# A change to a kernel

A Trainium2 kernel in raw Bass. Each change is traced through the code before it is run; then its result is given, and at the end why.

## The inputs

From the reference program:

~~~python
kernel_name = 'mk_hybrid_d1_jaxref_r8_bd9ab5'
~~~

The reference program's inputs, by name, type and shape:

~~~text
L0_attn_a_x: float32 [4, 1024, 256]
L0_attn_a_lora_start_indices: int32 [4]
L0_attn_a_Wq: float32 [256, 256]
L0_attn_a_Aq: float32 [4, 16, 256]
L0_attn_a_Bq: float32 [4, 256, 16]
L0_attn_a_Wk: float32 [256, 256]
L0_attn_a_Ak: float32 [4, 16, 256]
L0_attn_a_Bk: float32 [4, 256, 16]
L0_attn_a_Wv: float32 [256, 256]
L0_attn_a_Av: float32 [4, 16, 256]
L0_attn_a_Bv: float32 [4, 256, 16]
L0_attn_a_Wo: float32 [256, 256]
L0_attn_a_Ao: float32 [4, 16, 256]
L0_attn_a_Bo: float32 [4, 256, 16]
L0_attn_b_w_in: float32 [256, 1288]
L0_attn_b_conv_w: float32 [768, 4]
L0_attn_b_conv_b: float32 [768]
L0_attn_b_dt_bias: float32 [8]
L0_attn_b_A_log: float32 [8]
L0_attn_b_D: float32 [8]
L0_attn_b_norm_w: float32 [512]
L0_attn_b_w_out: float32 [512, 256]
L0_ffn_Wr: float32 [256, 4]
L0_ffn_br: float32 [4]
L0_ffn_Wg: float32 [4, 256, 1024]
L0_ffn_Wu: float32 [4, 256, 1024]
L0_ffn_Wd: float32 [4, 1024, 256]
~~~

## The kernel

This version passes the check below. Parts that the changes do not touch are left out, as marked.

~~~python
from contextlib import ExitStack
import numpy as np
import concourse.bass as bass
from concourse import mybir
F32 = mybir.dt.float32
F32R = mybir.dt.float32r
BF16 = mybir.dt.bfloat16
I32 = mybir.dt.int32
U32 = mybir.dt.uint32
ALU = mybir.AluOpType
ACT = mybir.ActivationFunctionType
AX = mybir.AxisListType.X
P = 128
BATCH, SEQ, D = 4, 1024, 256
DT = D // P
T = SEQ // P
NT = BATCH * T
HEADS, DH = 16, 16
GROUP = 4
GROUPS = HEADS // GROUP
ADAPTERS, RANK = 4, 16
EXPERTS, FF = 4, 1024
SLOTS = NT + EXPERTS - 1
# ... lines 24 to 28 left out
class Semaphores:
    def __init__(self, nc, ctx):
        self.nc, self.ctx, self.held = nc, ctx, {}
    def __call__(self, name):
        if name not in self.held:
            self.held[name] = self.ctx.enter_context(self.nc.semaphore(name))
# ... lines 35 to 45 left out
    def __call__(self, ins, wait=True):
# ... lines 47 to 53 left out
    step(nc.vector.memset(var_eps, 0.0), wait=False)
# ... lines 55 to 59 left out
def attention(nc, X, C, A):
    HALF = T // 2
    UNITS = BATCH * GROUPS
    BUFS = 5
    RING = 7
    BANKS = 4
# ... lines 66 to 71 left out
    NC = len(CHUNKS)
    TOTAL = 2 * UNITS * NC
# ... lines 74 to 81 left out
    def issued_after(N):
        return CUTS[N + 1]
# ... lines 84 to 87 left out
    def cut(at):
        whole = int(at)
        return min(TOTAL, 2 * NC * whole + sum(x <= at - whole for x in chunk_at) // 2 * 2)
    CUTS = [cut(1 + LEAD)] + [cut(1 + U + LEAD + core_at[n]) for U in range(UNITS) for n in range(CORE)]
    def max_piece_after(p):
        N = next(N for N in range(-1, UNITS * CORE) if issued_after(N) >= (p + 1) * NC)
        return N + 2
    MAX_AT = {}
    for p in range(2, 2 * UNITS):
        MAX_AT.setdefault(max_piece_after(p), []).append(p)
    LORA_AT, XT_AT, OUT_AT, QK_AT, V_AT, LORA_O_AT = (1, 4, 9), (6, 7, 12, 13), (15, 17, 19, 21), (2, 8, 14, 20), (2, 8, 14, 20), 11
    def pieces_after(U, n):
        b, s = U // GROUPS, U % GROUPS
        found = [("max", p) for p in MAX_AT.get(U * CORE + n, [])]
        if s == 0 and b + 1 < BATCH and n in LORA_AT:
            found.append(("lora", b + 1, LORA_AT.index(n)))
        if s == 0 and b + 1 < BATCH and n in XT_AT:
            found.append(("xt", b + 1, XT_AT.index(n)))
        if s == 0 and b >= 1 and n in OUT_AT:
            found.append(("out", b - 1, OUT_AT.index(n)))
        if s % 2 == 1 and b + 1 < BATCH and n in QK_AT:
            found.append(("qk", 2 * b + 2 + s // 2, QK_AT.index(n)))
        if s == 2 and b + 1 < BATCH and n in V_AT:
            found.append(("v", b + 1, V_AT.index(n)))
# ... lines 112 to 114 left out
    EARLY = ([("lora", 0, m) for m in range(2)] + [("xt", 0, i) for i in range(4)] + [("qk", 0, i) for i in range(4)] +
             [("lora", 0, m) for m in (2, 3)] + [("v", 0, i) for i in range(4)])
    AMID = {9: ("qk", 1, 0), 17: ("qk", 1, 1), 25: ("qk", 1, 2), 29: ("max", 0), 33: ("qk", 1, 3), 55: ("max", 1)}
    LATE = [("out", BATCH - 1, i) for i in range(4)]
    entries = list(EARLY)
    for k in range(CUTS[0]):
        entries.append(("chunk", k))
        if k in AMID:
            entries.append(AMID[k])
    for U in range(UNITS):
        for n in range(CORE):
            N = U * CORE + n
            entries += [("chunk", k) for k in range(issued_after(N - 1), issued_after(N))]
            entries += pieces_after(U, n)
    entries += LATE
    BANK = {e: i % BANKS for i, e in enumerate(entries)}
    BY_DVE = [e for e in entries if e[0] in ("lora", "out")]
    BY_ACT = [e for e in entries if e[0] in ("xt", "qk", "v", "max")]
    PIECES = [e for e in entries if e[0] != "chunk"]
# ... lines 134 to 139 left out
    BEFORE = {e: entries[i - BANKS] for i, e in enumerate(entries) if i >= BANKS}
    assert len(BANK) == len(entries)
    with ExitStack() as held, ExitStack() as ctx:
        sems = Semaphores(nc, held)
        def sb(name, shape, dt=F32):
            return ctx.enter_context(nc.sbuf_tensor("a_" + name, shape, dt))
        def sem(name):
            return sems("a_" + name)
        ps_e = ctx.enter_context(nc.psum_tensor("a_ps_e", [P, HEAD_BANKS, 512], F32))
        ps_m = ctx.enter_context(nc.psum_tensor("a_ps_m", [P, BANKS, 512], F32))
        ps_a = ctx.enter_context(nc.psum_tensor("a_ps_a", [P, 512], F32))
# ... lines 151 to 161 left out
        a_cat = sb("a_cat", [64, 4, D])
        low_and_less = sb("low_and_less", [P, 4, D])
        a_sel = low_and_less[0:64]
        w_t = sb("w_t", [P, 4, DT, D])
        b_t = sb("b_t", [64, 4, D])
        w_eff = sb("w_eff", [P, DT, 4, D])
# ... lines 168 to 174 left out
        xn = sb("xn", [P, HALF, D])
# ... lines 176 to 178 left out
        high = sb("high", [P, 2, 512])
        low = sb("low", [P, 2, 512])
        q_st = sb("q_st", [P, BUFS, SEQ], F32R)
        k_st = sb("k_st", [P, BUFS, SEQ], F32R)
        vals = sb("vals", [P, 2, T, (HEADS + 1) * 17])
        peak = sb("peak", [P, 2, 2, T, 2])
        less = sb("less", [P, 2, 2 * T])
        less_t = low_and_less[64:64 + 2 * T, 0].rearrange("p (a q) -> p a q", a=2)
        stats = C["stats"]
        scr = [nc.dram_tensor(f"a_scr_{n}", (2, HEADS // 2, 4, DH, SEQ), F32, kind="Internal").ap() for n in "qk"]
        sums_d = nc.dram_tensor("a_sums", (2, 2, 2, GROUP, 512), F32, kind="Internal").ap()
        inverse_d = nc.dram_tensor("a_inverse", (2, 2, 2 * GROUP, 512), F32, kind="Internal").ap()
# ... lines 191 to 201 left out
        pair_in = [C["sems"](f"rows_pair{i}") for i in range(BUFS)]
        rows_in = [C["sems"](f"rows_top{i}") for i in range(BUFS)]
        score_ps, chunk_max, less_ready = sem("score_ps"), sem("chunk_max"), sem("less_ready")
# ... lines 205 to 214 left out
        def parts(blk, i):
            if blk == 0 and i >= 2:
                return first_high[:, i % 2], first_low[:, i % 2]
            return high[:, i % 2], low[:, i % 2]
        def keep(eng, blk, i):
            eng.wait_ge(low_ready, 4 * blk + i + 1)
            n, half = i % 2, i // 2
            to = scr[n][blk % 2, :, :, :, half * 512:(half + 1) * 512]
            hi, lo = parts(blk, i)
            for c, part in enumerate(((hi, hi, None, lo), (hi, lo, None, hi))[n]):
                if part is not None:
                    eng.dma_start(to[:, c], part).then_inc(scr_out[i % 2], 16)
        block = ctx.enter_context(nc.Block())
        @block.sync
        def _(sp):
            x = A["x"]
            for m, name in enumerate("qkvo"):
                sp.dma_start(w_nat[:, m], A["W" + name].rearrange("(t p) d -> p t d", p=P)).then_inc(w_in, 16)
# ... lines 233 to 235 left out
            for m, name in enumerate("qkvo"):
                for t in range(2):
                    sp.dma_start(b_nat[:, m, t], A["B" + name][:, t * P:(t + 1) * P, :].rearrange("e p r -> p e r")
                                 ).then_inc(b_in, 16)
            sp.wait_ge(scr_ready, 2)
            for n in range(2):
                for par in range(2):
                    for half in range(2):
                        sp.dma_start(scr[n][par, :, 2, :, half * 512:(half + 1) * 512],
                                     high[:, n]).then_inc(scr_filled, 16)
# ... lines 246 to 251 left out
            def put_rows(p):
                sp.wait_ge(piece_act, ACT_NO["max", p] + 1)
                for r in range(2):
                    sp.dma_start(q_st[64 * r + 32:64 * r + 33, p % BUFS, :].bitcast(F32), less_t[r * T:(r + 1) * T, p % 2, :]).then_inc(rows_in[p % BUFS], 16)
            def collect(U, c):
                sp.wait_ge(acc_sb, 2 * U + c + 1)
                b, g = U // GROUPS, U % GROUPS
# ... lines 259 to 270 left out
                sp.dma_start(sums[:, c], sums_d[B % 2, c].rearrange("a u (k q) -> (a u k) q", q=32)
                             ).then_inc(sums_in[c], 16)
            def store_inverse(B, c):
                sp.wait_ge(inverted, 2 * B + c + 1)
                sp.dma_start(inverse_d[B % 2, c].rearrange("u (k q) -> (u k) q", q=32), sums[:, c]
                             ).then_inc(inverse_out[c], 16)
            def spread_inverse(B, c):
                sp.wait_ge(inverse_out[c], 16 * (B + 1))
                if B >= 1:
                    sp.wait_ge(normed, 2 * B - 1 + c)
                sp.dma_start(den[:, c], inverse_d[B % 2, c].unsqueeze(1).to_broadcast([2 * GROUP, DH, 512])
                             ).then_inc(den_in[c], 16)
            for i in range(4):
                swap(0, i)
            for i in (0, 2):
                keep(sp, 0, i)
            sp.wait_ge(pair_in[0], 32)
            for b in range(1, BATCH):
                sp.dma_start(X[:, b * T:(b + 1) * T], x[:, b * T:(b + 1) * T]).then_inc(x_in[b], 16)
            for i in range(3):
                swap(1, i)
            keep(sp, 1, 0)
            put_rows(0)
            swap(1, 3)
            for i in (1, 2):
                keep(sp, 1, i)
            put_rows(1)
            keep(sp, 1, 3)
            for U in range(UNITS):
                b, g = U // GROUPS, U % GROUPS
                more = b + 1 < BATCH
                for n in range(CORE):
                    for p in MAX_AT.get(U * CORE + n, []):
                        put_rows(p)
                    if U >= 1 and n == 2:
                        collect(U - 1, 1)
                    if U >= 2 and U % 2 == 0 and n == 4:
                        gather_sums(U - 1, 1)
                    if U >= 2 and U % 2 == 0 and n == 8:
                        store_inverse(U // 2 - 1, 1)
                    if U >= 2 and U % 2 == 0 and n == 10:
                        spread_inverse(U // 2 - 1, 1)
                    if g % 2 == 1 and more and n in (3, 9, 15, 21):
# ... lines 314 to 321 stand in the diff
                        gather_sums(U, 0)
                    if n == 18 and U % 2 == 1:
                        store_inverse(U // 2, 0)
                    if n == 20 and U % 2 == 1:
                        spread_inverse(U // 2, 0)
            collect(UNITS - 1, 1)
            gather_sums(UNITS - 1, 1)
            store_inverse(UNITS // 2 - 1, 1)
            spread_inverse(UNITS // 2 - 1, 1)
            sp.wait_ge(normed, UNITS)
        @block.vector
        def _(dve):
            step = Steps(dve, dve_step)
            step(nc.vector.memset(causal[:, 0:512 - P], 0.0))
            step(nc.vector.tensor_copy(causal[:, 512 - P:], C["neg"][:, 0]))
            dve.wait_ge(tables_in, 16 * 5)
            step(nc.vector.tensor_copy(starts[:], starts_i[:]))
            step(nc.vector.memset(picked[:], 0.0))
            for b in range(BATCH):
                step(nc.vector.tensor_scalar(picked[:, 0, 0:ADAPTERS], starts[:], float(b), None, ALU.is_le))
                step(nc.vector.tensor_reduce(picked[:, 1, 0:1], picked[:, 0, 0:ADAPTERS], AX, ALU.add))
                step(nc.vector.tensor_scalar(picked[:, 2, 0:1], picked[:, 1, 0:1], -1.0, 0.0, ALU.add, ALU.max))
                step(nc.vector.tensor_scalar(picked[:, 3, b:b + 1], picked[:, 2, 0:1], C["adapter"][0:64, :], None,
                                             ALU.is_equal))
            dve.sem_inc(picked_ready, 1)
            def row_moments(b, t):
                if t == 0:
                    dve.wait_ge(x_in[b], 32 if b == 0 else 16)
                step(nc.vector.bn_stats(stats[:, b * T + t], X[:, b * T + t]), wait=False)
            def moments(b):
                dve.wait_ge(dve_step, step.n)
                for t in range(b * T, (b + 1) * T):
                    step(nc.vector.bn_aggr(mean_var[:, t], stats[:, t]), wait=t + 1 == (b + 1) * T)
                nc.vector.tensor_scalar(var_eps[:, b * T:(b + 1) * T], mean_var[:, b * T:(b + 1) * T, 1], LN_EPS, None,
                                        ALU.add).then_inc(var_ready, 1)
            def norm(b, t):
                if t == 0:
                    dve.wait_ge(rstd_ready, b + 1)
                if t == 0 and b >= 1:
                    dve.wait_ge(piece_ps, PIECE_NO["xt", b - 1, 3] + 1)
                if t == HALF:
                    dve.wait_ge(piece_ps, PIECE_NO["xt", b, 1] + 1)
                nc.vector.tensor_scalar(xn[:, t % HALF], X[:, b * T + t], mean_var[:, b * T + t, 0:1],
                                        rstd[:, b * T + t:b * T + t + 1], ALU.subtract, ALU.mult).then_inc(xn_ready, 1)
            def merge(b, m):
# ... lines 367 to 370 left out
                nc.vector.tensor_tensor(w_eff[:, :, m, :], w_t[:, m], ps_m[:, BANK[e]].rearrange("p (t o) -> p t o", t=DT),
                                        ALU.add).then_inc(piece_dve, 1)
            def add_out(b, i):
# ... lines 374 to 376 left out
                nc.vector.tensor_tensor(to, to, ps_m[:, BANK[e]].rearrange("p (t d) -> p t d", t=2), ALU.add
                                        ).then_inc(piece_dve, 1)
            def maxima(k0, k1):
                for k in range(k0, k1):
                    p, (i, c, r) = k // NC, CHUNKS[k % NC]
                    bank, w = BANK["chunk", k], width(k)
                    dve.wait_ge(score_ps, k + 1)
                    if c == i // HALF:
                        nc.vector.tensor_tensor_reduce(ps_m[:, bank, 0:w], ps_m[:, bank, 0:w], causal[:, 512 - w:], 1.0,
                                                       MASKED, ALU.add, ALU.max, peak[:, p % 2, r, i, c:c + 1]
                                                       ).then_inc(chunk_max, 1)
                    else:
                        nc.vector.tensor_reduce(peak[:, p % 2, r, i, c:c + 1], ps_m[:, bank, 0:w], AX, ALU.max
                                                ).then_inc(chunk_max, 1)
                    if k % NC == NC - 1:
                        fold(p)
            def fold(p):
                at = peak[:, p % 2]
                dve.wait_ge(chunk_max, (p + 1) * NC)
# ... lines 396 to 398 left out
                nc.vector.tensor_scalar(less[:, p % 2].rearrange("p (r t) -> p r t", r=2), at[:, :, :, 0], -1.0, None,
# ... lines 400 to 433 left out
            for U in range(UNITS):
                b, g = U // GROUPS, U % GROUPS
                more = b + 1 < BATCH
                for n in range(CORE):
                    N = U * CORE + n
                    maxima(issued_after(N - 1), issued_after(N))
                    if g == 0 and more and n in LORA_AT:
                        merge(b + 1, LORA_AT.index(n))
                    if g == 2 and b >= 1 and n == LORA_O_AT:
                        merge(b, 3)
                    if g == 0 and b >= 1 and n in OUT_AT:
                        add_out(b - 1, OUT_AT.index(n))
                    if g == 0 and more and n in (2, 3, 8, 10):
                        t = 2 * (2, 3, 8, 10).index(n)
# ... lines 448 to 457 left out
            invert(UNITS // 2 - 1, 1)
# ... lines 459 to 462 left out
        def _(pool):
            nc.gpsimd.memset(high[:, 0], 0.0).then_inc(scr_ready, 1)
            nc.gpsimd.memset(high[:, 1], 1.0).then_inc(scr_ready, 1)
# ... lines 466 to 469 left out
            def select(b, m):
                if b >= 1:
                    pool.wait_ge(piece_ps, PIECE_NO["lora", b - 1, m] + 1)
                nc.gpsimd.tensor_tensor(a_sel[:, m], a_cat[:, m], picked[:, 3, b:b + 1].to_broadcast([64, D]), ALU.mult
# ... lines 474 to 488 left out
                hi, lo = parts(blk, i)
                nc.gpsimd.tensor_tensor(lo, raw[:, i], hi, ALU.subtract).then_inc(low_ready, 1)
            def load(p):
                blk = p // 4
                for k in range(2):
                    pool.wait_ge(scr_out[k], 96 * (blk + 1))
                if p == 0:
                    pool.wait_ge(scr_filled, 16 * 8)
                if p >= BUFS:
                    pool.wait_ge(shifted_ps, ((p - BUFS) // 2 + 1) * 2 * CORE)
                for n, to in enumerate((q_st, k_st)):
                    pool.dma_start(to[:, p % BUFS, :],
                                   scr[n][blk % 2, 2 * (p % 4):2 * (p % 4) + 2].rearrange("h c d q -> (h c d) q")
                                   ).then_inc(pair_in[p % BUFS], 16)
            def mask(U, n):
                M = U * CORE + n
                pool.wait_ge(exp_done, 2 * M + 2)
                q0 = begin(n // 2)
                tile = probs[:, M % RING, :, q0:q0 + P]
                nc.gpsimd.affine_select(tile, tile, [[0, 2], [1, P]], ALU.is_ge, 0.0, base=0, channel_multiplier=-1
                                        ).then_inc(masked, 1)
            def scale(B, c):
                pool.wait_ge(den_in[c], 16 * (B + 1))
                pool.wait_ge(out_in[c], 64 * (2 * B + 2))
                k = B % 2
                nc.gpsimd.tensor_tensor(out_t[:, k, c * 512:(c + 1) * 512], out_t[:, k, c * 512:(c + 1) * 512], den[:, c],
                                        ALU.mult).then_inc(normed, 1)
            inverse_std(0)
            pool.wait_ge(picked_ready, 1)
            for m in range(4):
                select(0, m)
            for i in range(4):
                remainder(0, i)
            for p in range(4):
                load(p)
            pool.wait_ge(rope_in, 16)
            for m in range(3):
                select(1, m)
            for i in range(4):
                for part in range(3):
                    rotate(1, i, part)
                if i >= 1:
                    remainder(1, i - 1)
# ... lines 532 to 539 stand in the diff
                for n in range(CORE):
                    if DIAG[n // 2]:
                        mask(U, n)
                    if g % 2 == 1 and more and n in ROPE_AT:
                        i, part = ROPE_AT[n]
                        if part < 3:
                            rotate(2 * b + 2 + g // 2, i, part)
                        else:
                            remainder(2 * b + 2 + g // 2, i)
                    if g % 2 == 0 and U >= 2 and (U - 1) // GROUPS + 1 < BATCH and n in ROPE_THEN:
                        blk, (i, part) = (U - 1) // GROUPS * 2 + 2 + (U - 1) % GROUPS // 2, ROPE_THEN[n]
                        if part < 3:
                            rotate(blk, i, part)
                        else:
                            remainder(blk, i)
                    if n == 0 and U >= 1 and U + 1 < UNITS:
                        load(2 * (U + 1) + 1)
                    if n == 14 and U + 2 < UNITS:
                        load(2 * (U + 2))
                    if g == 1 and b + 2 < BATCH and n == 22:
                        inverse_std(b + 2)
                    if g == 3 and b + 2 < BATCH and n in (10, 11, 12):
                        select(b + 2, n - 10)
                    if g == 2 and b >= 1 and n == 8:
                        select(b, 3)
                    if U % 2 == 1 and n == 23:
                        scale(U // 2, 0)
                    if U >= 2 and U % 2 == 0 and n == 13:
                        scale(U // 2 - 1, 1)
            scale(UNITS // 2 - 1, 1)
        @block.scalar
        def _(act):
            def evacuate(e):
                act.wait_ge(piece_ps, PIECE_NO[e] + 1)
                what, k, i = e[0], e[1], e[-1]
                bank = ps_m[:, BANK[e]]
                if what == "xt":
                    if k >= 1 and i == 0:
                        act.wait_ge(piece_ps, max(PIECE_NO["qk", 2 * k - 1, 3], PIECE_NO["v", k - 1, 3]) + 1)
                    nc.scalar.copy(x_t[:, i % 2, i // 2 * 512:i // 2 * 512 + 512], bank).then_inc(piece_act, 1)
                elif what == "qk":
                    if k >= 1:
                        act.wait_ge(low_ready, 4 * (k - 1) + i + 1)
                    nc.scalar.copy(raw[:, i], bank).then_inc(piece_act, 1)
                elif what == "v":
                    if k >= 2 and i == 0:
                        act.wait_ge(pv_done, (k - 1) * GROUPS * NS)
# ... lines 587 to 590 left out
                else:
                    if k >= 2:
                        act.wait_ge(rows_in[(k - 2) % BUFS], 32 * ((k - 2) // BUFS + 1))
# ... lines 594 to 607 left out
            def exponential(U, n):
                N = U * CORE + n
                if N >= RING:
                    act.wait_ge(pv_done, (N - RING) // 2 + 1)
                q0 = begin(n // 2)
                for r in range(2):
                    act.wait_ge(shifted_ps, 2 * N + r + 1)
                    nc.scalar.activation(probs[:, N % RING, r, q0:], ps_e[:, (2 * N + r) % HEAD_BANKS, q0:], ACT.Exp,
                                         scale=DH ** -0.5).then_inc(exp_done, 1)
            act.dma_start(starts_i[:], A["starts"].rearrange("(a n) -> a n", a=1).to_broadcast([64, ADAPTERS])
                          ).then_inc(tables_in, 16)
            for m, name in enumerate("qkvo"):
                act.dma_start(a_cat[:, m], A["A" + name].rearrange("e r d -> (e r) d")).then_inc(tables_in, 16)
            for m in range(4):
                act.wait_ge(wt_ps, m + 1)
                nc.scalar.copy(w_t[:, m], ps_e[:, m % HEAD_BANKS, :].rearrange("p (t d) -> p t d", t=DT)).then_inc(wt_sb, 1)
            act.dma_start(rope[:], A["rope"]).then_inc(rope_in, 16)
            for m in range(4):
                act.wait_ge(wt_ps, 5 + m)
                nc.scalar.copy(b_t[:, m], ps_e[0:64, (4 + m) % HEAD_BANKS, 0:D]).then_inc(wt_sb, 1)
            for e in EARLY:
                if e == ("v", 0, 0):
                    for i in range(4):
                        round_high(0, i)
                    for i in (1, 3):
                        keep(act, 0, i)
                if e in ACT_NO:
                    evacuate(e)
            for k in range(CUTS[0]):
                if k in AMID:
                    evacuate(AMID[k])
                if k in (25, 33, 41, 49):
                    round_high(1, (25, 33, 41, 49).index(k))
            for U in range(UNITS):
                b, g = U // GROUPS, U % GROUPS
                more = b + 1 < BATCH
                for n in range(CORE):
                    exponential(U, n)
                    for e in pieces_after(U, n):
                        if e in ACT_NO:
                            evacuate(e)
                    if U >= 1 and n == 2:
                        take_sums(U - 1, 1)
                    if n == 10:
# ... lines 652 to 658 stand in the diff
        def _(pe):
            ident = C["ident"]
            pe.wait_ge(w_in, 16 * 4)
            for m in range(4):
                if m >= HEAD_BANKS:
                    pe.wait_ge(wt_sb, m - HEAD_BANKS + 1)
                for d in range(DT):
                    for o in range(2):
                        last = nc.tensor.transpose(ps_e[:, m % HEAD_BANKS, d * D + o * P:d * D + o * P + P],
                                                   w_nat[:, m, o, d * P:(d + 1) * P], ident)
                last.then_inc(wt_ps, 1)
            pe.wait_ge(b_in, 16 * 8)
            for m in range(4):
                pe.wait_ge(wt_sb, 4 + m - HEAD_BANKS + 1)
                for o in range(2):
                    last = nc.tensor.transpose(ps_e[0:64, (4 + m) % HEAD_BANKS, o * P:(o + 1) * P],
                                               b_nat[:, m, o].rearrange("p e r -> p (e r)"), ident)
                last.then_inc(wt_ps, 1)
            def bank_of(e):
                if e in BEFORE:
                    old = BEFORE[e]
                    if old[0] == "chunk":
                        pe.wait_ge(chunk_max, old[1] + 1)
                    elif old in ACT_NO:
                        pe.wait_ge(piece_act, ACT_NO[old] + 1)
                    else:
                        pe.wait_ge(piece_dve, DVE_NO[old] + 1)
                return ps_m[:, BANK[e]]
            def low_rank(b, m):
                bank = bank_of(("lora", b, m))
                pe.wait_ge(selected, SELECT_NO[b, m] + 1)
                if b == 0:
                    pe.wait_ge(wt_sb, 5 + m)
                for d in range(DT):
                    last = nc.tensor.matmul(bank[:, d * D:(d + 1) * D], a_sel[:, m, d * P:(d + 1) * P], b_t[:, m],
                                            start=(d == 0), stop=(d == DT - 1), skip_group_check=True)
                last.then_inc(piece_ps, 1)
            def turn_x(b, i):
                bank = bank_of(("xt", b, i))
                d, half = i % 2, i // 2
                pe.wait_ge(xn_ready, b * T + half * HALF + HALF)
                for t in range(HALF):
                    last = nc.tensor.transpose(bank[:, t * P:(t + 1) * P], xn[:, t, d * P:(d + 1) * P], ident)
                last.then_inc(piece_ps, 1)
# ... lines 703 to 711 left out
            def values(b, i):
# ... lines 713 to 715 left out
                for t in range(2):
                    for d in range(DT):
                        last = nc.tensor.matmul(bank[:, t * D:(t + 1) * D], x_t[:, d, (2 * i + t) * P:(2 * i + t + 1) * P],
                                                w_eff[:, d, 2], start=(d == 0), stop=(d == DT - 1))
                last.then_inc(piece_ps, 1)
            def project_out(b, i):
# ... lines 722 to 724 left out
                for t in range(2):
                    for d in range(DT):
                        last = nc.tensor.matmul(bank[:, t * D:(t + 1) * D],
# ... lines 728 to 730 left out
            def turn_less(p):
                bank = bank_of(("max", p))
                pe.wait_ge(less_ready, p + 1)
                nc.tensor.transpose(bank[0:2 * T, 0:P], less[:, p % 2], ident).then_inc(piece_ps, 1)
# ... lines 735 to 739 left out
                elif e[0] == "qk":
                    project(e[1], e[2])
                elif e[0] == "v":
                    values(e[1], e[2])
                elif e[0] == "out":
                    project_out(e[1], e[2])
                else:
                    turn_less(e[1])
            def scores(k):
                p, (i, c, _) = k // NC, CHUNKS[k % NC]
                banks = [bank_of(("chunk", k + r)) for r in range(2)]
                if k % NC == 0:
                    pe.wait_ge(pair_in[p % BUFS], 32 * (p // BUFS + 1))
                w = width(k)
                for r in range(2):
                    nc.tensor.matmul(banks[r][:, 0:w], q_st[rows(r), p % BUFS, i * P:(i + 1) * P],
                                     k_st[rows(r), p % BUFS, 512 * c:512 * c + w], start=True, stop=True
                                     ).then_inc(score_ps, 1)
            def shifted(U, n):
                N, p = U * CORE + n, 2 * U + n % 2
                c, j = STEPS[n // 2]
                q0 = begin(n // 2)
                if n < 2:
                    pe.wait_ge(rows_in[p % BUFS], 32 * (p // BUFS + 1))
                if N >= 1:
                    pe.wait_ge(exp_done, max(2 * N + 2 - HEAD_BANKS, 1))
                for r in range(2):
                    nc.tensor.matmul(ps_e[:, (2 * N + r) % HEAD_BANKS, q0:], k_st[rows(r), p % BUFS, j * P:(j + 1) * P],
                                     q_st[rows(r), p % BUFS, 512 * c + q0:512 * (c + 1)], start=True, stop=True
                                     ).then_inc(shifted_ps, 1)
            def weigh(U, m):
                c, j = STEPS[m]
                b, g = U // GROUPS, U % GROUPS
                pe.wait_ge(exp_done, 2 * (U * CORE + 2 * m + 2))
                pe.wait_ge(masked, 2 * (U * sum(DIAG) + sum(DIAG[:m + 1])))
                if m == 0 and g == 0:
                    pe.wait_ge(piece_act, ACT_NO["v", b, 3] + 1)
                if j == 0 and (U, m) != (0, 0):
                    pe.wait_ge(acc_sb, 2 * U + c)
                q0 = begin(m)
                for u in range(GROUP):
                    h = g * GROUP + u
                    last = nc.tensor.matmul(ps_a[32 * u:32 * u + 32, q0:], vals[:, b % 2, j, 17 * h:17 * h + 32],
# ... lines 783 to 788 stand in the diff
                scores(k)
                if k + 1 in AMID:
                    piece(AMID[k + 1])
            for U in range(UNITS):
                for n in range(CORE):
                    N = U * CORE + n
                    shifted(U, n)
                    for k in range(issued_after(N - 1), issued_after(N), 2):
                        scores(k)
                    for e in pieces_after(U, n):
# ... lines 799 to 804 stand in the diff
                piece(e)
        ctx.close()
        sems.clear("a_")
def routed_ffn(nc, X, C, F, name):
    FT = FF // P
    HALVES = 2
    PER = NT // HALVES
    XE = 4
    MARKS = 3
    with ExitStack() as held, ExitStack() as ctx:
        sems = Semaphores(nc, held)
        def sb(n, shape, dt=F32):
            return ctx.enter_context(nc.sbuf_tensor(name + n, shape, dt))
        def sem(n):
            return sems(name + n)
        ps_g = ctx.enter_context(nc.psum_tensor(name + "ps_g", [P, 2, 512], F32))
        ps_u = ctx.enter_context(nc.psum_tensor(name + "ps_u", [P, 2, 512], F32))
        ps_h = ctx.enter_context(nc.psum_tensor(name + "ps_h", [P, 2, 512], F32))
        ps_x = ctx.enter_context(nc.psum_tensor(name + "ps_x", [P, 512], F32))
        ps_y = ctx.enter_context(nc.psum_tensor(name + "ps_y", [P, 512], F32))
        w_gu = sb("w_gu", [P, EXPERTS, DT, 2, FF])
        w_hi = sb("w_hi", [P, EXPERTS, DT, 2 * FF], F32R)
        w_d = sb("w_d", [P, EXPERTS, FT, D])
        w_r = sb("w_r", [P, DT, 32])
        lanes = sb("lanes", [P, 1 + P])
        b_r = sb("b_r", [P, EXPERTS])
        mean_var = sb("mean_var", [P, NT, 2])
        var_eps = sb("var_eps", [P, NT])
        rstd = sb("rstd", [P, NT])
        logits = sb("logits", [P, NT, EXPERTS])
        w_sums = sb("w_sums", [P, EXPERTS])
        shift = sb("shift", [P, NT, EXPERTS])
        best = sb("best", [P, NT])
        expd = sb("expd", [P, NT, EXPERTS])
        top_w = sb("top_w", [P, NT])
        hot = sb("hot", [P, NT, EXPERTS])
        taken = sb("taken", [P, NT])
        hot_b = sb("hot_b", [P, NT, EXPERTS], BF16)
        before_b = sb("before_b", [P, P], BF16)
        ones_b = sb("ones_b", [P, P], BF16)
        ones = sb("ones", [P, NT])
        upto = sb("upto", [P, NT, EXPERTS])
        place = sb("place", [P, NT, EXPERTS])
        over = sb("over", [P, EXPERTS, NT])
        tiles = sb("tiles", [P, EXPERTS])
        first = sb("first", [P, EXPERTS])
# ... lines 851 to 872 left out
        hid_t = flat[:, 0:FF]
        rows = flat[:, FF:FF + 2 * D].rearrange("p (a d) -> p a d", a=2)
        xe = flat[:, free:free + XE * D].rearrange("p (a d) -> p a d", a=XE)
        xe_n = flat[:, free + XE * D:free + (XE + 2) * D].rearrange("p (a d) -> p a d", a=2)
        gate, hid = (flat[:, free + (XE + 2) * D + FF * k:free + (XE + 2) * D + FF * (k + 1)] for k in range(2))
        xe_hi = sb("xe_hi", [P, D], F32R)
        xe_lo = sb("xe_lo", [P, D], F32R)
        warm = sb("warm", [P, 1])
        loaded, saved, cleared, wd_in = (sem(n) for n in ("loaded", "saved", "cleared", "wd_in"))
        w_in = [sem(f"w_in{e}") for e in range(EXPERTS)]
# ... lines 883 to 901 left out
        PIECES = [(e, d) for e in range(EXPERTS) for d in range(DT)]
# ... lines 903 to 905 left out
        block = ctx.enter_context(nc.Block())
        @block.sync
        def _(sp):
            sp.wait_ge(cleared, 1)
            sp.dma_start(w_r[:, :, 0:EXPERTS], F["Wr"].rearrange("(t p) e -> p t e", p=P)).then_inc(loaded, 16)
            sp.dma_start(b_r[:], F["br"].rearrange("(a e) -> a e", a=1).to_broadcast([P, EXPERTS])).then_inc(loaded, 16)
            sp.dma_start(lanes[:], F["lanes"]).then_inc(loaded, 16)
            for e in range(EXPERTS):
# ... lines 914 to 919 left out
            for e in range(EXPERTS):
                sp.dma_start(w_d[:, e], F["Wd"][e].rearrange("(t p) d -> p t d", p=P)).then_inc(wd_in, 16)
# ... lines 922 to 928 left out
        def _(dve):
# ... lines 930 to 934 left out
            step(nc.vector.tensor_copy(before_b[:], C["before"]))
# ... lines 936 to 949 left out
            def all_experts(v):
                return v.unsqueeze(2).to_broadcast([P, NT, EXPERTS])
            dve.wait_ge(sums_ps, 1)
            nc.vector.tensor_copy(w_sums[:], ps_y[:, 0:EXPERTS]).then_inc(sums_taken, 1)
# ... lines 954 to 956 left out
            per_tile = [P, NT, EXPERTS]
# ... lines 958 to 961 left out
            def scores(h):
                some = slice(h * PER, (h + 1) * PER)
                dve.wait_ge(turned_ps, h + 1)
                step(nc.vector.tensor_tensor(
                    logits[:, some].rearrange("p (u k) e -> p u k e", k=4),
                    (ps_x, ps_y)[h][:].rearrange("p (k u c) -> p u k c", k=4, u=4)[:, :, :, 0:EXPERTS],
                    rstd[:, some].rearrange("p (u k) -> p u k", k=4).unsqueeze(3).to_broadcast([P, 4, 4, EXPERTS]),
# ... lines 969 to 981 left out
            for e in range(1, EXPERTS):
# ... lines 983 to 986 left out
            totals = ps_g[:, 1, 0:P].rearrange("p (t e) -> p t e", e=EXPERTS)
            for e in range(EXPERTS):
                step(nc.vector.tensor_tensor_scan(upto[:, :, e], ones[:], totals[:, :, e], 0.0, ALU.mult, ALU.add),
                     wait=e + 1 == EXPERTS)
            step(nc.vector.tensor_tensor(place[:], upto[:], totals, ALU.subtract))
            step(nc.vector.tensor_tensor(place[:], place[:], ps_g[:, 0, 0:P].rearrange("p (t e) -> p t e", e=EXPERTS),
                                         ALU.add))
            step(nc.vector.tensor_tensor(over[:], upto[:, NT - 1, :].unsqueeze(2).to_broadcast([P, EXPERTS, NT]),
                                         C["tile_tokens"].unsqueeze(1).to_broadcast([P, EXPERTS, NT]), ALU.is_gt))
            step(nc.vector.tensor_reduce(tiles[:], over[:], AX, ALU.add))
            step(nc.vector.memset(first[:], 0.0))
            for e in range(1, EXPERTS):
                step(nc.vector.tensor_tensor(first[:, e:e + 1], first[:, e - 1:e], tiles[:, e - 1:e], ALU.add))
            step(nc.vector.tensor_scalar(over[:, :, 0], first[:], float(P), None, ALU.mult))
            step(nc.vector.tensor_tensor(place[:], place[:], over[:, :, 0].unsqueeze(1).to_broadcast([P, NT, EXPERTS]),
# ... lines 1002 to 1022 left out
            for e in range(2, EXPERTS):
# ... lines 1024 to 1063 left out
            def take(j):
                dve.wait_ge(xe_ps, j + 1)
                nc.vector.tensor_copy(xe_hi[:], ps_x[:, 0:D]).then_inc(xe_sb, 1)
                dve.wait_ge(xe_sb, j + 1)
                nc.vector.tensor_tensor(xe_lo[:], ps_x[:, 0:D], xe_hi[:].bitcast(F32), ALU.subtract
                                        ).then_inc(xe_split, 1)
            def combine(j):
                dve.wait_ge(up_ps, j + 1)
                dve.wait_ge(gate_sb, j + 1)
                nc.vector.tensor_tensor(hid, gate, ps_u[:].rearrange("p b f -> p (b f)"), ALU.mult
# ... lines 1074 to 1077 left out
            def result(j):
# ... lines 1079 to 1081 left out
                nc.vector.scalar_tensor_tensor(rows[:, j % 2], ps_y[:, 0:D], scale[:, j:j + 1], xe[:, j % XE], ALU.mult,
# ... lines 1083 to 1195 left out
        def _(pe):
# ... lines 1197 to 1260 left out
            def up(j, e):
# ... lines 1262 to 1265 left out
                for k, ps, done in ((0, ps_g, gate_ps), (1, ps_u, up_ps)):
                    for c in range(FF // 512):
                        col = k * FF + c * 512
                        high = w_hi[:, bass.ds(e, 1), :, col:col + 512]
                        low = w_gu[:, bass.ds(e, 1), :, k, c * 512:(c + 1) * 512].bitcast(F32R)
                        terms = [(xe_hi, high), (xe_hi, low), (xe_lo, high)]
# ... lines 1272 to 1279 left out
            def down(j, e):
                pe.wait_ge(ht_lo, j + 1)
                pe.wait_ge(ht_hi, j + 1)
                if j == 0:
                    pe.wait_ge(wd_in, 16 * EXPERTS)
# ... lines 1285 to 1287 left out
                for f in range(FT):
                    last = nc.tensor.matmul(ps_y[:, 0:D], hid_t[:, f * P:(f + 1) * P],
# ... lines 1290 to 1292 left out
            def turn_hidden(j):
                pe.wait_ge(hid_ready, j + 1)
                for f in range(FT):
                    last = nc.tensor.transpose(ps_h[:, f // 4, (f % 4) * P:(f % 4 + 1) * P], hid[:, f * P:(f + 1) * P],
                                               ident)
                last.then_inc(ht_ps, 1)
            def expert_of(j):
                return pe.value_load(owner_i[0:1, j:j + 1], min_val=0, max_val=EXPERTS - 1)
# ... lines 1301 to 1314 left out
def mamba(nc, X, C, M):
# ... lines 1316 to 1321 left out
    with ExitStack() as ctx:
        def sb(n, shape, dt=F32):
            return ctx.enter_context(nc.sbuf_tensor("m_" + n, shape, dt))
        def sem(n):
            return C["sems"]("m_" + n)
        def ps(n, banks=1):
            return ctx.enter_context(nc.psum_tensor("m_ps_" + n, [P, banks, 512], F32))
        ps_r, ps_t, ps_b, ps_y, ps_o, ps_s, ps_z = ps("r", 2), ps("t"), ps("b"), ps("y"), ps("o"), ps("s"), ps("z")
        w_in = sb("w_in", [P, DT, IN_PROJ])
        w_out = sb("w_out", [P, ZT, D])
# ... lines 1332 to 1342 left out
        xn = sb("xn", [P, T, D])
# ... lines 1344 to 1370 left out
        acs_d = nc.dram_tensor("m_acs_rows", (2, T, MHEADS, P), F32, kind="Internal").ap()
# ... lines 1372 to 1387 left out
        block = ctx.enter_context(nc.Block())
# ... lines 1389 to 1392 left out
        def _(sp):
            sp.dma_start(w_in[:], M["w_in"].rearrange("(t p) e -> p t e", p=P)).then_inc(loaded, 16)
            sp.dma_start(w_out[:], M["w_out"].rearrange("(t p) d -> p t d", p=P)).then_inc(loaded, 16)
            with nc.allow_non_contiguous_dma(reason="a few hundred words of parameters"):
# ... lines 1397 to 1399 left out
                for k in range(2):
                    sp.dma_start(skip[k * HDIM:(k + 1) * HDIM, :],
                                 M["D"].rearrange("(a t two) -> two a t", a=1, two=2)[k].to_broadcast([HDIM, ZT])
# ... lines 1403 to 1428 left out
        def _(dve):
# ... lines 1430 to 1527 left out
            def last(N):
# ... lines 1529 to 1531 left out
                nc.vector.scalar_tensor_tensor(X[:, N], ps_z[:, 0, 0:D], rms[:], X[:, N], ALU.mult, ALU.add
# ... lines 1533 to 1566 left out
        def _(pool):
            pool.wait_ge(stats_ready, 1)
            inverse_root(nc, rstd[:], var_eps[:], C).then_inc(rstd_ready, 1)
            def keep(b, t):
                N = b * T + t
                pool.wait_ge(xn_ready, N + 1)
                nc.gpsimd.tensor_tensor(X[:, N], X[:, N], xn[:, t], ALU.add).then_inc(xn_added, 1)
# ... lines 1574 to 1593 left out
            for t in range(T):
                keep(0, t)
            for b in range(BATCH):
# ... lines 1597 to 1603 left out
                for t in range(T):
# ... lines 1605 to 1609 left out
                    if b + 1 < BATCH:
                        keep(b + 1, t)
            root(NT - 1)
        @block.scalar
        def _(act):
# ... lines 1615 to 1681 left out
            for b in range(BATCH):
# ... lines 1683 to 1702 left out
                for t in range(T):
# ... lines 1704 to 1709 left out
                    if b + 1 < BATCH and t in XT_AT:
                        turned_x(b + 1, XT_AT.index(t))
# ... lines 1712 to 1716 left out
        def _(pe):
# ... lines 1718 to 1816 left out
            def output(N):
# ... lines 1818 to 1820 left out
                for k in range(ZT):
                    one = nc.tensor.matmul(ps_z[:, 0, 0:D], y_t[:, k * P:(k + 1) * P], w_out[:, k], start=(k == 0),
# ... lines 1823 to 1828 left out
            for b in range(BATCH):
# ... lines 1830 to 1842 left out
                tokens(b, 0)
                gram(b, 0)
                off(b, 0)
                for t in range(T):
                    N = b * T + t
                    if t + 1 < T:
                        add_state(b, t)
                    skips(b, t)
                    diagonal(b, t)
                    if t + 1 < T:
                        tokens(b, t + 1)
                    if t >= 1:
                        turn_y(N - 1)
                    if t + 1 < T:
                        off(b, t + 1)
                        gram(b, t + 1)
                    if t >= 1:
                        output(N - 1)
                    if b + 1 < BATCH and t in XT_AT:
                        turn_x(b + 1, XT_AT.index(t))
                    if b + 1 < BATCH and t == DT_AT:
                        sizes(b + 1)
            turn_y(NT - 1)
            output(NT - 1)
def constants():
    i = np.arange(P)
    inv = (10000.0 ** (-np.arange(0, DH, 2) / DH)).astype(np.float32)
    ang = (np.arange(SEQ, dtype=np.float32)[:, None] * inv[None, :]).astype(np.float32)
    cos, sin = np.cos(ang), np.sin(ang)
    rope = np.stack([np.repeat(cos, 2, 1), np.stack([-sin, sin], -1).reshape(SEQ, DH)], 0).astype(np.float32)
    rope = np.ascontiguousarray(np.tile(rope.transpose(2, 0, 1), (P // DH, 1, 1)))
    neg = np.stack([np.where(i[None, :] > i[:, None], MASKED, 0.0), np.where(i[None, :] < i[:, None], MASKED, 0.0)], 1)
    table = np.zeros((P, CONSTS), np.float32)
    table[:, 0:P] = np.eye(P)
    table[:, P:3 * P] = neg.reshape(P, 2 * P)
    table[:, 3 * P:4 * P] = (i[:, None] < i[None, :])
    table[:, 4 * P:5 * P] = (i[:, None] <= i[None, :])
    table[:, 5 * P] = i // RANK
    table[:, 5 * P + 1:5 * P + 1 + SLOTS] = np.arange(SLOTS)
    table[:, 5 * P + 1 + SLOTS:5 * P + 1 + SLOTS + NT] = P * np.arange(NT)
    table[:, CONSTS - 1] = -0.5
    lanes = np.concatenate([i[:, None], np.tile(i[None, :], (P, 1))], 1).astype(np.float32)
    return {"const_table": table, "const_rope": rope, "const_lanes": lanes}
# ... lines 1886 to 1894 stand in the diff
            "upto": table[:, 4 * P:5 * P],
            "minus_half": table[:, CONSTS - 1:CONSTS],
            "adapter": table[:, 5 * P:5 * P + 1],
            "slot_no": table[:, 5 * P + 1:5 * P + 1 + SLOTS],
            "tile_tokens": table[:, 5 * P + 1 + SLOTS:CONSTS - 1],
# ... lines 1900 to 1905 stand in the diff
            def _(sp):
                sp.dma_start(table[:], I["const_table"]).then_inc(begun, 16)
                sp.wait_ge(begun, 16)
        for phase in phases:
            phase(nc, X, C, I, out)
# ... lines 1911 to 1916 stand in the diff
    def phase(nc, X, C, I, out):
        F = {k: I["L0_ffn_" + k] for k in ("Wr", "br", "Wg", "Wu", "Wd")}
        F["lanes"] = I["const_lanes"]
        F["x_rows"] = nc.dram_tensor(which + "x_rows", (NT * P, D), F32, kind="Internal").ap()
        F["turn"] = ("g1_", "g2_").index(which)
        F["y_rows"] = (nc.dram_tensor(which + "y_rows", (NT * P, D), F32, kind="Internal").ap() if F["turn"] == 0
                       else out.rearrange("b s d -> (b s) d"))
        routed_ffn(nc, X, C, F, which)
    return phase
def phase_mamba(nc, X, C, I, out):
    mamba(nc, X, C, {k: I["L0_attn_b_" + k]
                     for k in ("w_in", "conv_w", "conv_b", "dt_bias", "A_log", "D", "norm_w", "w_out")})
PHASES = [phase_attention, phase_ffn("g1_"), phase_mamba, phase_ffn("g2_")]
def kernel(**inputs):
    import concourse.bacc as bacc
    from concourse.bass_utils import run_bass_kernel_spmd
    nc = bacc.Bacc("TRN2", target_bir_lowering=False, num_devices=1)
    arrays = {k: np.ascontiguousarray(v) for k, v in {**inputs, **constants()}.items()}
    I = {k: nc.dram_tensor(k, a.shape, mybir.dt.from_np(a.dtype), kind="ExternalInput").ap()
         for k, a in arrays.items()}
    out = nc.dram_tensor("out", (BATCH, SEQ, D), F32, kind="ExternalOutput").ap()
    program(nc, I, out, PHASES)
    return run_bass_kernel_spmd(nc, [arrays], core_ids=[0]).results[0]["out"]
~~~

## The check

Each version is built for the chip and then run in the instruction-level simulator with its race detector on. The run must end, and the outputs must be finite and agree with the reference within bounds. A version can fail by a data race, a semaphore race, a deadlock, NaN or inf, wrong values, a read of memory that it has not written, or a refusal by the build. The simulator fills memory that was never written with NaN and refuses most reads of bytes that still belong to an earlier tile.

## Change 1, to the kernel above

~~~diff
--- before.py
+++ after.py
@@ -314,8 +314,8 @@
                         swap(2 * b + 2 + g // 2, (3, 9, 15, 21).index(n))
                     if g % 2 == 1 and more and n in (14, 20):
                         keep(sp, 2 * b + 2 + g // 2, (14, 20).index(n))
-                    if g % 2 == 0 and U >= 2 and (U - 1) // GROUPS + 1 < BATCH and n in (3, 9):
-                        keep(sp, (U - 1) // GROUPS * 2 + 2 + (U - 1) % GROUPS // 2, 2 + (3, 9).index(n))
+                    if g % 2 == 0 and U >= 2 and (U - 1) // GROUPS + 1 < BATCH and n in (5, 11):
+                        keep(sp, (U - 1) // GROUPS * 2 + 2 + (U - 1) % GROUPS // 2, 2 + (5, 11).index(n))
                     if n == (22 if g == 0 else 11):
                         collect(U, 0)
                     if n == 13 and U % 2 == 1:
@@ -532,8 +532,8 @@
             inverse_std(1)
             remainder(1, 3)
             ROPE_AT = {5: (0, 0), 6: (0, 1), 7: (0, 2), 11: (1, 0), 12: (0, 3), 13: (1, 1), 14: (1, 2), 17: (2, 0),
-                       18: (1, 3), 19: (2, 1), 20: (2, 2), 23: (3, 0)}
-            ROPE_THEN = {0: (3, 1), 1: (2, 3), 2: (3, 2), 7: (3, 3)}
+                       18: (1, 3), 19: (2, 1), 20: (2, 2)}
+            ROPE_THEN = {1: (3, 0), 2: (3, 1), 3: (2, 3), 4: (3, 2), 9: (3, 3)}
             for U in range(UNITS):
                 b, g = U // GROUPS, U % GROUPS
                 more = b + 1 < BATCH
@@ -652,7 +652,7 @@
                         take_sums(U, 0)
                     if g % 2 == 1 and more and n in (10, 16, 23):
                         round_high(2 * b + 2 + g // 2, (10, 16, 23).index(n))
-                    if g % 2 == 0 and U >= 2 and (U - 1) // GROUPS + 1 < BATCH and n == 5:
+                    if g % 2 == 0 and U >= 2 and (U - 1) // GROUPS + 1 < BATCH and n == 7:
                         round_high((U - 1) // GROUPS * 2 + 2 + (U - 1) % GROUPS // 2, 3)
             take_sums(UNITS - 1, 1)
         @block.tensor
@@ -783,6 +783,12 @@
                                             probs[:, (U * CORE + 2 * m + u // 2) % RING, u % 2, q0:], start=(j == 0),
                                             stop=(j == HALF * (c + 1) - 1), tile_position=(0, 32 * u))
                 last.then_inc(pv_done, 1)
+            last_bank = BANK["chunk", TOTAL - 1]
+            assert all(BANK[e] != last_bank for e in entries[entries.index(("chunk", TOTAL - 1)) + 1:-len(LATE)])
+            def keep_warm():
+                pe.wait_ge(chunk_max, TOTAL)
+                nc.tensor.matmul(ps_m[:, last_bank], q_st[:, (2 * UNITS - 3) % BUFS, 0:P],
+                                 k_st[:, (2 * UNITS - 3) % BUFS, 0:512], start=True, stop=True)
             for e in EARLY:
                 piece(e)
             for k in range(0, CUTS[0], 2):
@@ -799,6 +805,8 @@
                         piece(e)
                     if n % 2 == 0 and N >= 4:
                         weigh((N - 4) // CORE, (N - 4) % CORE // 2)
+                    if N >= 2 and issued_after(N - 2) == TOTAL:
+                        keep_warm()
             for m in (NS - 2, NS - 1):
                 weigh(UNITS - 1, m)
             for e in LATE:
@@ -1886,9 +1894,12 @@
 CONSTS = 5 * P + 1 + SLOTS + NT + 1
 def program(nc, I, out, phases):
     with ExitStack() as ctx:
+        with ExitStack() as under:
+            hid = [under.enter_context(nc.sbuf_tensor("hidden_" + k, [P, FF], F32R)) for k in ("high", "less")]
         X = ctx.enter_context(nc.sbuf_tensor("x_res", [P, NT, D], F32))
         table = ctx.enter_context(nc.sbuf_tensor("table", [P, CONSTS], F32))
         C = {
+            "hid": hid,
             "ident": table[:, 0:P],
             "neg": table[:, P:3 * P].rearrange("p (a k) -> p a k", a=2),
             "before": table[:, 3 * P:4 * P],
@@ -1900,6 +1911,7 @@
         }
         C["stats"] = ctx.enter_context(nc.sbuf_tensor("row_statistics", [P, NT, 6], F32))
         C["sems"] = Semaphores(nc, ctx)
+        C["wd_rows"] = nc.dram_tensor("down_rows", (EXPERTS * P, 2 * FF // P * D), F32, kind="Internal").ap()
         C["begun"] = begun = ctx.enter_context(nc.semaphore("begun"))
         with nc.Block() as block:
             @block.sync
@@ -1911,6 +1923,7 @@
 def phase_attention(nc, X, C, I, out):
     A = {k: I["L0_attn_a_" + k] for k in ("Wq", "Wk", "Wv", "Wo", "Aq", "Ak", "Av", "Ao", "Bq", "Bk", "Bv", "Bo")}
     A["x"] = I["L0_attn_a_x"].rearrange("b (t p) d -> p (b t) d", p=P)
+    A["Wd"] = I["L0_ffn_Wd"]
     A["starts"], A["rope"] = I["L0_attn_a_lora_start_indices"], I["const_rope"]
     attention(nc, X, C, A)
 def phase_ffn(which):
~~~

### Trace

1. The diff, hunk by hunk.
 - SP: `keep` of parts 2 and 3 of a block moves from n = 3, 9 to n = 5, 11 of the following even unit (`scr`, `scr_out`, `low_ready`).
 - Pool: rotation (3,0) moves from n = 23 of the odd unit to n = 1 of the next; `ROPE_THEN` becomes {1: (3,0), 2: (3,1), 3: (2,3), 4: (3,2), 9: (3,3)}.
 - ACT: `round_high(blk, 3)` moves from n = 5 to n = 7.
 - PE: new `keep_warm`, one matmul into `ps_m[:, last_bank]` from slot (2*16-3)%5 = 4 of `q_st` and `k_st`, behind `chunk_max >= TOTAL`, with no increment; it is called in the core loop once `issued_after(N - 2) == TOTAL`.
 - `program`: two [128,1024] F32R tensors allocated and released before `X`, kept as `C["hid"]`; a DRAM tensor `C["wd_rows"]`; `A["Wd"]`.

2. Guards of the moved rope work. The condition for the tail is g even, U >= 2, `(U - 1) // GROUPS + 1 < BATCH`. For U = 2 the block is 0*2+2+0 = 2, begun at U = 1 as 2*0+2+0 = 2. For U = 4 it is 3, begun at U = 3. For U = 12 it is 4+2+1 = 7, begun at U = 11 as 2*2+2+1 = 7. For U = 14, 13//4+1 = 4 fails, and U = 13 with b = 3 starts nothing. So (3,0) still runs exactly once per block.

3. Is the Pool order of the rope parts altered? The old order was (3,0), (3,1), (2,3), (3,2), (3,3). The new order is the same. Any count taken over rotations or remainders therefore names the same instruction. Temporaries inside `rotate` are in left-out lines, but their users keep their sequence among themselves. Crossing neighbours are the masks of the first steps, `load(2U+3)` at n = 0, `scale(U//2, 0)` at n = 23 and `select(b, 3)` at n = 8, and these touch `probs`, the stacks, `out_t` and `a_sel`, not `raw`.

4. Can the moves close a wait cycle? Take U = 2, block 2.
 - Pool n = 0: `load(7)` waits `scr_out >= 96*2`, which is block 1, and `shifted_ps >= 2*48`, units 0 and 1. PE needs none of the moved block 2 work for those.
 - Pool n = 1 to 4: rotations (3,0), (3,1), remainder 2, rotation (3,2). Remainder 2 needs `round_high(2, 2)`, on ACT at n = 23 of U = 1, and rotation (2,2) stands before that on Pool at n = 20.
 - ACT n = 7: `round_high(2, 3)` needs the rotation from Pool n = 4. Masks up to n = 4 wait `exp_done` of steps that ACT issued before n = 7.
 - Pool n = 9: remainder 3 needs ACT n = 7. Masks up to n = 9 need only exponentials that stand before that `round_high` on ACT, and ACT waits at n = 7 only for Pool n <= 4, so no cycle arises here.
 - SP n = 5 waits low_ready 4*2+2+1 = 11, given at Pool n = 3; SP n = 11 waits 12, given at Pool n = 9.
 - Pool n = 14: `load(8)` waits `scr_out >= 96*3` = 288, fed by SP n = 11.
 Every arrow goes to an earlier position.

5. SP's own order changed: keep(3) now follows `spread_inverse(U//2-1, 1)` at n = 10. That waits `inverse_out[1]` and, for B >= 1, `normed >= 2B`. For U = 4, B = 1, this is 2: scale(0,0) at U = 1, n = 23, and scale(0,1) at U = 2, n = 13. Both are past. Pool's scale(B,1) at n = 13 needs the spread from n = 10, which does not stand behind the keep. `collect(U, 0)` for g = 2 at n = 11 still follows the keep and needs `take_sums` on ACT at n = 10.

6. Reuse after the later keeps. Parts 2 and 3 share `high` and `low` halves with 0 and 1 of the next block. The next writer is `round_high(3, 0)` at U = 3, n = 10, a whole unit after SP n = 5 of U = 2. `raw[:, i]` is rewritten only behind `act.wait_ge(low_ready, 4 * (k - 1) + i + 1)`, which names the remainder itself. The waits inside `round_high` and `remainder` are in left-out lines; their counts follow an order that did not change.

7. `keep_warm`: when does it first run? Chunks are 4 rows with one column block and 4 with two, times two r, so NC = 24 and TOTAL = 2*16*24 = 768. `cut` reaches 768 when 1+U+LEAD+core_at[n] comes to 16. LEAD is left out, but only pieces 0 to 3 are loaded before Pool's unit 0, and load(4) comes at n = 14 behind masks, so the passing code needs CUTS[0] <= 96, hence LEAD below about 1. With core_at at most 1, U = 13 gives less than 16. The first call is then at U = 14, n >= 2.

8. Are the operand bytes written and stable? Slot 4 holds p = 4, 9, 14, 19, 24, 29; the next would be 34, which does not exist. `put_rows(29)` writes partitions 32 and 96. PE in `shifted(14, 1)` waited `rows_in[4] >= 32 * (29 // 5 + 1)` = 192, all six row pairs, and in `scores` it waited `pair_in[4] >= 192`. DMAs count 16 each, so the full totals mean landed data. The call at n >= 2 stands after both. The new matmul reads all 128 partitions: 2 heads * 4 parts * 16. Parts 0, 1, 3 come from `keep`, part 2 from the 0.0 and 1.0 fills, so no partition is unwritten.

9. Operand legality: F32R stationary 128x128, F32R moving 128x512, output 512 fp32, which is one 2 KiB bank. `scores` uses the same dtypes on halves of the rows.

10. Bank ownership. Could DVE still read `last_bank`? `pe.wait_ge(chunk_max, TOTAL)` follows every maxima, including the masked write-back. Could a later piece hold it? After the last chunk come at most max 30, max 31 and ("lora", 3, 3) (U = 14, n = 11), three entries, so banks +1, +2, +3. The fourth would collide, but out pieces for b = 2 fall in U = 12. The assertion holds.

11. The LATE pieces do take `last_bank`. They are issued on PE after all `keep_warm` calls; the Trainium skill's TensorE page states that matmuls start and complete in program order, and `add_out` reads only after their `piece_ps`. Their `start=True` clears the bits that `keep_warm` set. No other open accumulation lies in that bank, since `weigh` accumulates in `ps_a`.

12. Does the new wait block PE? max 31 is placed by `return N + 2` at the step where `keep_warm` first fires, and `turn_less(31)` is issued before it, already waiting `less_ready >= 32`, which comes after fold(31) and therefore after all 768 maxima. The new wait adds nothing.

13. `program`: 8 KiB is taken and given back before `X` exists, so the peak does not grow. Nothing printed reads or writes `C["hid"]`, `C["wd_rows"]` (512 x 4096) or `A["Wd"]`. The bytes under `X` belong to `X` alone in use.

14. Weighing: no fault was met. The riskiest access is `keep_warm` writing a bank that DVE reduces and that LATE pieces later use; `pe.wait_ge(chunk_max, TOTAL)`, the assertion and PE order close it, and `rows_in[4] >= 192` closes its operand read. Remaining doubt lies in left-out waits of `rotate` and `round_high`. The forecast is that the version passes.

Verdict before the run: it passes the check (chance of passing: 88 in 100).

### Result

The version passed the check. It also gave the right result on a Trainium2 chip.

## Why change 1 passed

A near version failed with a data race:

~~~text
RaceCondition: Single-core race (core 0)
WRITE(a_q_st) without proper synchronization with prior op READ(a_q_st) which is PE instruction #2520, but this WRITE is only synchronized with PE instructions through #2512. The current op is SDMA packets on HWDGE queue of SP (qSPDynamicHW) engines 0,1,2,3,4,5,6,7 (#429 on engine 0).
Prior Instruction I-10542 :  PE Matmult wait:S[a_chunk_max]>=768 out=[dt.float32@a_ps_m_set+1024:[[2048, 128], [1, 512]]] in=[dt.float32r@a_k_st_set+1024:[[5120, 128], [1, 512]], dt.float32r@a_q_st_set+1024:[[5120, 128], [1, 128]]] start_tensor_calc=True stop_tensor_calc=True tile_size=(128, 128) tile_position=(0, 0) 
[cut]
~~~

From that version to this one:

~~~diff
--- before.py
+++ after.py
@@ -788,6 +788,6 @@
             def keep_warm():
                 pe.wait_ge(chunk_max, TOTAL)
-                nc.tensor.matmul(ps_m[:, last_bank], q_st[:, (2 * UNITS - 1) % BUFS, 0:P],
-                                 k_st[:, (2 * UNITS - 1) % BUFS, 0:512], start=True, stop=True)
+                nc.tensor.matmul(ps_m[:, last_bank], q_st[:, (2 * UNITS - 3) % BUFS, 0:P],
+                                 k_st[:, (2 * UNITS - 3) % BUFS, 0:512], start=True, stop=True)
             for e in EARLY:
                 piece(e)
~~~

The place most easily broken is the operand read of `keep_warm`. The matmul increments nothing, so another engine can be ordered behind it only through a later PE increment. No such wait is added here, so its slot must have no later writer that is not already ordered behind such an increment. `(2 * UNITS - 3) % BUFS` is 29 % 5 = 4. Slot 4 holds p = 4, 9, 14, 19, 24, 29; a p = 34 does not exist. Its last row writes are complete once `shifted(14, 1)` has waited `rows_in[4]` for 32 * 6 = 192, and `scores` waited `pair_in[4]` for 192.

The near version read 31 % 5 = 1. The message shows this slot as `a_k_st_set+1024`, with wait `S[a_chunk_max]>=768`. The racing write is an SP DMA into `a_q_st`. The only printed SP write into that tensor is in `put_rows`, and its last call on slot 1 is `put_rows(31)`. That DMA waits `piece_act` for ("max", 31), which follows `turn_less(31)`. `return N + 2` and `issued_after(N - 2) == TOTAL` place piece and first warm matmul at the same step, the piece first. So the DMA is ordered behind PE only up to an earlier instruction, #2512 in the message, and not behind the warm read #2520. The wait on `chunk_max` orders DVE's reads of the bank, not this DMA.

In the output bank, that wait, the assertion and the matmul program order stated by the Trainium skill's TensorE page keep `last_bank` safe.

The trace in hindsight. The forecast was right. Step 8 decided it: slot 4, six row pairs, both totals 192, no p = 34. Steps 10 to 12 closed the bank and the new wait, with TOTAL = 768 as the message shows. Step 7 rests on left-out `LEAD`, `core_at` and `chunk_at`; its bound "With core_at at most 1" is an assumption, and step 8 needs its placement of the first call after `shifted(14, 1)`. Step 6 left the waits inside `round_high` and `remainder` open. The pass settles those doubts for the simulator, and the correct chip result found no harm there. The trace did not name slot 1 as the slot that would have raced.

To carry over. When a filler matmul that increments no semaphore is added to keep TensorE busy, list every writer of its operand slots, DMAs of single rows included, and check that each is either waited for on PE before the read or ordered behind the increment of a later PE matmul, transpose or drain.
